# A change to a kernel

A Trainium2 kernel in raw Bass. Each change is traced through the code before it is run; then its result is given, and at the end why.

## The inputs

From the reference program:

~~~python
kernel_name = 'mk_sandwich_d1_jaxref_r4_4d6cee'
~~~

The reference program's inputs, by name, type and shape:

~~~text
L0_attn_x: float32 [8, 512, 256]
L0_attn_norm_w: float32 [256]
L0_attn_norm_b: float32 [256]
L0_attn_in_w: float32 [1024, 256]
L0_attn_in_b: float32 [1024]
L0_attn_conv_w: float32 [512, 1, 4]
L0_attn_conv_b: float32 [512]
L0_attn_xproj_w: float32 [33, 512]
L0_attn_A_log: float32 [16]
L0_attn_D: float32 [512]
L0_attn_out_w: float32 [256, 512]
L0_attn_out_b: float32 [256]
L0_ffn_n1_w: float32 [256]
L0_ffn_n2_w: float32 [256]
L0_ffn_wq: float32 [256, 256]
L0_ffn_wk: float32 [256, 256]
L0_ffn_wv: float32 [256, 256]
L0_ffn_wo: float32 [256, 256]
L0_ffn_qn_w: float32 [16]
L0_ffn_kn_w: float32 [16]
L0_ffn_gate_w: float32 [4, 256]
L0_ffn_e0_up: float32 [512, 256]
L0_ffn_e0_down: float32 [256, 512]
L0_ffn_e1_w1: float32 [512, 256]
L0_ffn_e1_w2: float32 [512, 256]
L0_ffn_e1_down: float32 [256, 512]
L0_ffn_e2_l1: float32 [512, 256]
L0_ffn_e2_l2: float32 [512, 512]
L0_ffn_e2_l3: float32 [512, 512]
L0_ffn_e2_l4: float32 [256, 512]
L0_ffn_e3_down: float32 [256, 256]
L0_ffn_e3_up: float32 [512, 256]
L0_ffn_e3_out: float32 [256, 512]
~~~

## The kernel

This version passes the check below. Parts that the changes do not touch are left out, as marked.

~~~python
from contextlib import ExitStack
import concourse.bass as bass
from concourse import mybir
F32 = mybir.dt.float32
F32R = mybir.dt.float32r
BF16 = mybir.dt.bfloat16
U32 = mybir.dt.uint32
I32 = mybir.dt.int32
ACT = mybir.ActivationFunctionType
ALU = mybir.AluOpType
AX = mybir.AxisListType
P = 128
EPS_LN = 1e-5
EPS_RMS = 1.1920929e-07
MASKED = -1e30
class Links:
    def __init__(self, eng, sem, per):
        self.eng, self.sem, self.per, self.base, self.k = eng, sem, per, 0, 0
    def batch(self, b):
        assert self.k in (0, self.per), (self.k, self.per)
        self.base, self.k = b * self.per, 0
    def __call__(self, ins):
        self.k += 1
        ins.then_inc(self.sem, 1)
        self.eng.wait_ge(self.sem, self.base + self.k)
class Banks:
    def __init__(self, tiles, full, moved, uses):
        self.tiles, self.full, self.moved = tiles, full, moved
        self.n = len(tiles)
        self.order = {} if isinstance(uses, int) else {name: n for n, name in enumerate(uses)}
# ... lines 31 to 53 left out
    def now_full(self, ins, use):
        ins.then_inc(self.full[self.at(use)[0]], 1)
    def now_moved(self, ins, use):
        ins.then_inc(self.moved[self.at(use)[0]], 1)
# ... lines 58 to 69 left out
def alone(eng, passed):
    eng.sem_inc(passed, 1)
def one(b):
    return slice(b, b + 1) if isinstance(b, int) else bass.ds(b, 1)
def of_batch(t, b):
    return t[b] if isinstance(b, int) else t[bass.ds(b, 1)].rearrange("b p i d -> (b p) i d")
def mixer_attention_experts(nc, d, scratch, out):
    B, T, D = d["x"].shape
    NT = T // P
    KC = D // P
    DI = d["out_w"].shape[1] * P
    IC = DI // P
    HD = 16
# ... lines 83 to 86 left out
    ZM = 64
    DO = D - ZM
# ... lines 89 to 92 left out
    x_dram, out_dram = (t.rearrange("b (i p) d -> b p i d", p=P) for t in (d["x"], out))
    x1_dram, xr_dram = (t.rearrange("b (i p) d -> b p i d", p=P) for t in scratch[0:2])
    q_dram, k_dram = scratch[2:4]
    with ExitStack() as ctx:
        def sem(name):
            return ctx.enter_context(nc.semaphore(name))
# ... lines 99 to 101 left out
        with ExitStack() as first:
# ... lines 103 to 112 left out
            wo = sb("wo", [P, KC, DO])
# ... lines 114 to 124 left out
            out_b = sb("out_b", [P, D])
# ... lines 126 to 134 left out
            mv = sb("mv", [P, NT, 2])
            mv1 = sb("mv1", [P, NT, 2])
            mvf = sb("mvf", [P, NT, 2])
            sm = sb("sm", [P, 8, NT])
            hz = sb("hz", [P, NT, D])
# ... lines 140 to 149 left out
            pt = sb("pt", [P, PTS, T])
            oTs = sb("oTs", [P, T])
            rc = sb("rc", [P, NT, 4])
            otok = sb("otok", [P, NT, D])
            oT = sb("oT", [P, KC, T])
            w_stage = pt[:, 0:8, :].rearrange("p s t -> p (s t)")
            win_f = w_stage[:, 0:KC * 2 * DI].rearrange("p (k n) -> p k n", k=KC)
# ... lines 157 to 168 stand in the diff
                return [f"{name}{i}" for slot in range(NPAIR * UNITS) for name in table for i in due(table, name, slot)]
            f_order, o_order = in_order(FRONT), in_order(ODD)
            fb = Banks(banks[0:3], [sem(f"front_full{i}") for i in range(3)],
                       [sem(f"front_moved{i}") for i in range(3)], f_order)
            ob = Banks(banks[3:4], [sem("o_full")], [sem("o_moved")], o_order)
            mx_bank, st_bank = banks[4:6], banks[6:8]
            mx_full, mx_read = sem("mx_full"), sem("mx_read")
            st_full, exp_done = sem("st_full"), sem("exp_done")
            w_loaded, consts, w_hi, bias_mm, w_ready = (
                sem(n) for n in ("w_loaded", "consts", "w_hi", "bias_mm", "w_ready"))
            x_loaded, x1_stored, xin_stored = sem("x_loaded"), sem("x1_stored"), sem("xin_stored")
            stats, scales, z_ready, z_hi = sem("stats"), sem("scales"), sem("z_ready"), sem("z_hi")
            conv_done, silu_done, p_ready, y_ready = (
                sem(n) for n in ("conv_done", "silu_done", "p_ready", "y_ready"))
            ub_ready, x1_ready, xin_ready, hz_ready = sem("ub_ready"), sem("x1_ready"), sem("xin_ready"), sem("hz_ready")
            h_hi, sq_summed, qk_normed, qk_hi = sem("h_hi"), sem("sq_summed"), sem("qk_normed"), sem("qk_hi")
            qk_out = [sem("qk_out0"), sem("qk_out1")]
            v_placed = sem("v_placed")
            stacked = [sem(f"stacked{i}") for i in range(SLOTS)]
            nm_ready = sem("nm_ready")
            rows = [sem("rows0"), sem("rows1")]
# ... lines 190 to 195 stand in the diff
                full, three, two, one = (3, 2, 1, 0) if descending else (0, 1, 2, 3)
                res = []
                for h in range(2):
                    res.append([(h, full, 0, w(full))])
                    res.append([(h, three, 0, w(three)), (h, one, w(three), w(one))])
                res.append([(0, two, 0, w(two)), (1, two, w(two), w(two))])
                return res
# ... lines 203 to 208 left out
            def all_turns(eng, turn):
                assert B > 4
# ... lines 211 to 213 left out
                with eng.Fori(1, B - 3) as a:
                    turn(a + 2, a - 1, a, a + 1, a + 1, a + 2)
                turn(B - 1, B - 4, B - 3, B - 2, B - 2, B - 1)
                turn(B, B - 3, B - 2, B - 1, B - 1, None)
                turn(B + 1, B - 2, B - 1, None, None, None)
                turn(B + 2, B - 1, None, None, None, None)
            def of_pair(att, nxt, pair):
# ... lines 221 to 226 stand in the diff
                @block.sync
                def _(sp):
                    for dst, src in ((win_f, d["in_w"]), (wqkv_f, d["wqkv"]), (wout[:], d["out_w"]),
                                     (wo[:], d["wo"]), (wc, d["xproj_w"][:, :, 1 + HD:1 + 2 * HD]),
                                     (vecs[:], d["vecs"]), (out_b[:], d["out_b"])):
                        sp.dma_start(dst, src).then_inc(w_loaded, 16)
                    def store_qk(t, b):
                        for c in range(4):
                            fb.wait_moved(sp, t, f"qt{c}")
                            alone(sp, passed)
                            for part in range(2):
                                if c < 2:
                                    dst = q_dram[one(b), :, part, :, c, :].rearrange("b r d t -> (b r) d t")
                                else:
                                    dst = k_dram[one(b), :, :, part, c - 2, :].rearrange("b r d t -> (b r) d t")
                                sp.dma_start(dst, qkT[:, c % 2, part, :].bitcast(F32)).then_inc(qk_out[c % 2], 16)
                    def stack(b, pair):
                        s = pair % SLOTS
                        if pair == 0:
                            sp.wait_ge(qk_out[0], 64 * b + 64)
                            sp.wait_ge(qk_out[1], 64 * b + 64)
                            alone(sp, passed)
                        if pair >= SLOTS or not is_first(b):
                            sp.wait_ge(st_full, b * PU + (pair - SLOTS + 1) * UNITS)
                            alone(sp, passed)
# ... lines 252 to 259 left out
                    def load_residual(t, b):
                        ob.wait_full(sp, t, "t-1")
                        alone(sp, passed)
                        sp.wait_ge(xin_stored, 16 * (b + 1))
                        alone(sp, passed)
                        sp.dma_start(otok[:], of_batch(xr_dram, b)).then_inc(res_loaded, 16)
                    def store_xr(t, b):
                        ob.wait_moved(sp, t, "wo-1")
                        alone(sp, passed)
                        sp.dma_start(of_batch(xr_dram, b), otok[:]).then_inc(xr_stored, 16)
                    def turn(t, tail, att, nxt, qkv, mix):
                        for p in range(NPAIR):
                            if p == 4 and qkv is not None and att is None:
                                store_qk(t, qkv)
                            if of_pair(att, nxt, p + 1) is not None:
                                max_rows(t, (p + 1) % NPAIR, p + 1)
                            if p == 4 and qkv is not None and att is not None:
                                store_qk(t, qkv)
                            if of_pair(att, nxt, p + 4) is not None:
                                stack(*of_pair(att, nxt, p + 4))
                            if p == 1 and tail is not None:
                                load_residual(t, tail)
                            if p == 2 and tail is not None:
                                store_xr(t, tail)
                    all_turns(sp, turn)
                    sp.wait_ge(xr_stored, 16 * B)
                @block.gpsimd
                def _(pool):
# ... lines 288 to 292 left out
                    nc.gpsimd.memset(xi[:], 0.0).then_inc(pool_pre, 1)
                    pool.wait_ge(pool_pre, 1)
                    nc.gpsimd.affine_select(out=ident[:], in_=ident[:], compare_op=ALU.not_equal, fill=1.0,
                                            base=0, pattern=[[-1, P]], channel_multiplier=1)
                    nc.gpsimd.affine_select(out=mask_q[:], in_=mask_q[:], compare_op=ALU.is_ge, fill=MASKED,
                                            base=0, pattern=[[-1, P]], channel_multiplier=1)
                    nc.gpsimd.affine_select(out=mask_k[:], in_=mask_k[:], compare_op=ALU.is_ge, fill=MASKED,
# ... lines 300 to 309 stand in the diff
                        link(tt(t, var, r0, ALU.mult))
                        link(tt(e, t, r0, ALU.mult))
                        alone(pool, passed)
# ... lines 313 to 338 stand in the diff
                        fb.wait_moved(pool, t - 1, "v1")
                        if tail is not None:
                            ob.wait_full(pool, t, "pv-0")
                        alone(pool, passed)
                        for i in range(NT):
                            last = nc.gpsimd.tensor_copy(v[:, i, :, 0:HD], v2[:, i, :].rearrange("p (h d) -> p h d", d=HD))
                        last.then_inc(v_placed, 1)
# ... lines 346 to 367 stand in the diff
                            last.then_inc(p_ready, 1)
                            pool.wait_ge(stats, b * 3 + 2)
# ... lines 370 to 383 stand in the diff
                @block.scalar
                def _(act):
                    activation, copy = nc.scalar.activation, ACT.Copy
                    for s in fb.moved + ob.moved:
                        act.sem_inc(s, 1)
                    act.sem_inc(exp_done, 2)
                    act.wait_ge(w_loaded, 16 * 7)
# ... lines 391 to 393 left out
                    def move_hi(t, use, dst, w, ready):
                        bank = fb.wait_full(act, t, use)
                        activation(dst, bank[:], copy, scale=w).then_inc(ready, 1)
                    def in_proj(t, m):
                        bank = fb.wait_full(act, t, f"in{m}")
                        dst = xi[:, m, 3:] if m < IC else sz[:, m - IC, :]
                        fb.now_moved(activation(dst, bank[:], ACT.Identity, bias=b_in[:, m:m + 1]), f"in{m}")
# ... lines 401 to 406 left out
                    def gate(t):
                        bank = fb.wait_full(act, t, "gate0")
                        fb.now_moved(activation(th[:], bank[:], ACT.Tanh, scale=0.5), "gate0")
                    def raw_and_squares(t, b, i):
                        bank = fb.wait_full(act, t, f"qk{i}")
                        activation(qk_raw[:, i, :], bank[:], copy)
                        act.wait_ge(sq_summed, b * NT + i + 1)
                        fb.now_moved(activation(sq[:, i % 2, :], bank[:], ACT.Square), f"qk{i}")
                    def qk_transposed(t, b, c):
                        if c >= 2 or not is_first(b):
                            act.wait_ge(qk_out[c % 2], b * 64 + (c // 2) * 32)
                        move_hi(t, f"qt{c}", qkT[:, c % 2, 0, :], at["qn_w"] if c < 2 else at["kn_w"], qk_hi)
                    def values(t, b, i):
                        bank = fb.wait_full(act, t, f"v{i}")
                        if i == 0 and not is_first(b):
                            act.wait_ge(v_placed, b)
                        fb.now_moved(activation(v2[:, i, :], bank[:, 0:D], copy), f"v{i}")
                    def minus_max(t, b, pair, slot_pair):
                        bank = ob.wait_full(act, t, f"mt{slot_pair - 1}")
                        if pair >= 2 or not is_first(b):
# ... lines 427 to 432 left out
                    def o_move(t, use, dst):
                        bank = ob.wait_full(act, t, use)
                        ob.now_moved(activation(dst, bank[:], copy), use)
                    def turn(t, tail, att, nxt, qkv, mix):
                        for slot in range(PU):
                            p, n = slot // UNITS, slot % UNITS
                            if att is not None:
                                exps(att, p, n)
                            if tail is not None:
                                if due(ODD, "pv-", slot):
                                    o_move(t, "pv-0", oTs[:])
                                for c in due(ODD, "t-", slot):
                                    o_move(t, f"t-{c}", oT[:, c, :])
                            if att is not None:
                                for g in due(ODD, "pv", slot):
                                    o_move(t, f"pv{g}", oTs[:])
                            if n == MT and of_pair(att, nxt, p + 1) is not None:
                                minus_max(t, *of_pair(att, nxt, p + 1), p + 1)
                            if mix is not None:
                                for c in due(FRONT, "zt", slot):
                                    move_hi(t, f"zt{c}", zT_h[:, c, :], at["norm_w"][:, c:c + 1], z_hi)
                                for m in due(FRONT, "in", slot):
                                    in_proj(t, m)
                            if qkv is not None:
                                for c in due(FRONT, "ht", slot):
                                    move_hi(t, f"ht{c}", zT_h[:, c, :], at["n1_w"][:, c:c + 1], h_hi)
                            if mix is not None and slot == SILU:
                                silus(t, mix)
                            if qkv is not None:
                                for i in due(FRONT, "qk", slot):
                                    raw_and_squares(t, qkv, i)
                            if mix is not None and due(FRONT, "gate", slot):
                                gate(t)
                            if qkv is not None:
                                for i in due(FRONT, "v", slot):
                                    values(t, qkv, i)
                                for c in due(FRONT, "qt", slot):
                                    qk_transposed(t, qkv, c)
# ... lines 471 to 477 stand in the diff
                    nc.vector.memset(qS[:].bitcast(F32), 0.0)
                    nc.vector.memset(kS[0:SR].bitcast(F32), 0.0)
                    nc.vector.memset(kS[SR:P].bitcast(F32), 1.0)
                    dve.wait_ge(w_loaded, 16 * 7)
                    ts(wout[:], wout[:], 0.5, None, op0=ALU.mult)
                    ts(d2[:], at["D"], 2.0, 1.0, op0=ALU.mult, op1=ALU.add)
                    ts(at["qn_w"], at["qn_w"], float(HD) ** -0.5, None, op0=ALU.mult)
                    nc.vector.tensor_reduce(gate_col[:], wc, AX.X, ALU.add).then_inc(dve_pre, 1)
                    dve.wait_ge(dve_pre, 1)
                    for c in range(IC):
                        ts(wgate[:, c, :], gate_col[:, c:c + 1].to_broadcast([P, P]), 1.0 / HD, None, op0=ALU.mult)
                    dve.wait_ge(w_hi, 1)
                    tt(win_l[:], win_f, win_h[:].bitcast(F32), ALU.subtract)
                    tt(wqkv_l[:], wqkv_f, wqkv_h[:].bitcast(F32), ALU.subtract)
                    dve.wait_ge(bias_mm, 1)
                    tt(b_in[:], mx_bank[0][:, 0:2 * IC], at["in_b"], ALU.add).then_inc(w_ready, 1)
                    def normed(dst, src, m_v, scale):
                        for i in range(NT):
# ... lines 496 to 502 stand in the diff
                        alone(dve, passed)
                        for i in range(NT):
                            last = nc.vector.bn_aggr(m_v[:, i, :], st6[:, i, :])
# ... lines 506 to 513 stand in the diff
                        bank = fb.wait_full(dve, t, use)
                        dve.wait_ge(ready, count)
                        fb.now_moved(stt(dst, bank[:], w, hi.bitcast(F32), ALU.mult, ALU.subtract), use)
                    def conv(t, step):
                        for m in range(IC):
                            j = step - m
                            if not 0 <= j < 4:
# ... lines 521 to 524 left out
                            if j == 0:
                                last = ts(xc[:, m, :], xi[:, m, 0:T], w, at["conv_b"][:, m:m + 1], op0=ALU.mult, op1=ALU.add)
                            else:
                                last = stt(xc[:, m, :], xi[:, m, j:j + T], w, xc[:, m, :], ALU.mult, ALU.add)
                        if step < IC + 2:
                            link(last)
                        else:
                            last.then_inc(conv_done, 1)
                    def y(t, b):
                        fb.wait_moved(dve, t, "gate0")
                        dve.wait_ge(p_ready, b + 1)
                        for c in range(IC):
                            last = stt(sz[:, c, :], th[:], d2[:, c:c + 1], sz[:, c, :], ALU.add, ALU.mult)
                        last.then_inc(y_ready, 1)
                    def mixer_out(t, b, k):
                        dve.wait_ge(ub_ready, b + 1)
                        bank = fb.wait_full(dve, t, f"out{k}")
                        fb.now_moved(tt(z[:, 2 * k:2 * k + 2, :], bank[:].rearrange("p (i d) -> p i d", d=D),
                                        u[:, 2 * k:2 * k + 2, :], ALU.add), f"out{k}")
# ... lines 544 to 563 stand in the diff
                                                AX.X, ALU.add).then_inc(sq_summed, 1)
                    def guess_rsqrt(b):
                        dve.wait_ge(sq_summed, b * NT + NT + 2)
                        qlink(ts(ms[:], ms[:], 1.0 / HD, EPS_RMS, op0=ALU.mult, op1=ALU.add))
                        qlink(ts(rqk[:].bitcast(I32), ms[:].bitcast(I32), -0.5, float(0x5f3759df), op0=ALU.mult, op1=ALU.add))
                    def newton(b, step):
                        qlink(tt(nt[:], rqk[:], rqk[:], ALU.mult))
                        qlink(stt(nt[:], nt[:], -0.5, ms[:], ALU.mult, ALU.mult))
                        qlink(stt(rqk[:], nt[:], 1.5, rqk[:], ALU.add, ALU.mult))
                    def scale_qk():
                        for i in range(NT):
                            a = qk_raw[:, i, :].rearrange("p (h d) -> p h d", d=HD)
                            last = tt(a, a, rqk[:, i * 2 * H:(i + 1) * 2 * H].unsqueeze(2).to_broadcast([P, 2 * H, HD]), ALU.mult)
# ... lines 577 to 588 left out
                    def minus_max(b, pair):
                        k, m = b * NPAIR + pair, mxs[:, pair % 2, :]
                        dve.wait_ge(mx_read, b * PU + (pair + 1) * UNITS + 2)
                        ts(nm[:, pair % 2, 0:8], m, -1.0, None, op0=ALU.mult).then_inc(nm_ready, 1)
# ... lines 593 to 595 left out
                    def o_norm(t, b, g, use):
                        bank = ob.wait_full(dve, t, use)[:].rearrange("p (i q e) -> p i q e", q=4, e=32)
                        if g == 0 and not is_first(b):
# ... lines 599 to 601 left out
                        for e in range(2):
                            pair = 2 * g + e
                            dst = otok[:].rearrange("p i (h f) -> p i h f", h=2)[:, :, :, HD * pair:HD * (pair + 1)]
                            last = tt(dst, bank[:, :, 2 * e:2 * e + 2, 0:HD],
                                      rc[:, :, 2 * e:2 * e + 2].unsqueeze(3).to_broadcast([P, NT, 2, HD]), ALU.mult)
                        ob.now_moved(last, use)
                    def wo_add(t, b, k):
                        bank = ob.wait_full(dve, t, f"wo-{k}")
                        dve.wait_ge(res_loaded, 16 * (b + 1))
                        dst = otok[:, 2 * k:2 * k + 2, ZM:]
                        ob.now_moved(tt(dst, bank[:, 0:2 * DO].rearrange("p (i d) -> p i d", d=DO), dst, ALU.add), f"wo-{k}")
# ... lines 613 to 618 stand in the diff
                            p, n = slot // UNITS, slot % UNITS
                            if of_pair(att, nxt, p + 2) is not None:
                                maxima(*of_pair(att, nxt, p + 2), n)
                                if n == 4:
                                    minus_max(*of_pair(att, nxt, p + 2))
                            if tail is not None:
                                if due(ODD, "ot-", slot):
                                    o_norm(t, tail, 3, "ot-0")
                                for k in due(ODD, "wo-", slot):
                                    wo_add(t, tail, k)
                            if att is not None:
# ... lines 630 to 637 stand in the diff
                                    move_lo(t, f"zt{c}", zT_l[:, c, :], zT_h[:, c, :], at["norm_w"][:, c:c + 1],
                                            z_hi, mix * KC + c + 1)
                            if qkv is not None:
                                for c in due(FRONT, "ht", slot):
                                    move_lo(t, f"ht{c}", zT_l[:, c, :], zT_h[:, c, :], at["n1_w"][:, c:c + 1],
                                            h_hi, qkv * KC + c + 1)
                                for i in due(FRONT, "qk", slot - 1):
                                    sum_squares(t, i)
                                if slot == GUESS:
                                    guess_rsqrt(qkv)
                                for k in range(3):
                                    if slot == (GUESS, *NEWTON)[k]:
                                        newton(qkv, k)
                                if slot == SCALE:
                                    scale_qk()
                                for c in due(FRONT, "qt", slot):
                                    w = at["qn_w"] if c < 2 else at["kn_w"]
                                    move_lo(t, f"qt{c}", qkT[:, c % 2, 1, :], qkT[:, c % 2, 0, :], w, qk_hi, qkv * 4 + c + 1)
                            if mix is not None:
                                step = slot - FRONT["in"][0] - 1
                                if 0 <= step < IC + 3:
                                    conv(t, step)
                                if slot == Y:
                                    y(t, mix)
                                for k in due(FRONT, "out", slot):
                                    mixer_out(t, mix, k)
                                if slot == STATS_OUT:
                                    out_stats(t)
                                if slot == X1:
                                    make_x1(mix)
                                if slot in (X1 + 1, X1 + 2):
                                    add_x1(mix, slot - X1 - 1)
                                if slot == X1 + 3:
                                    x1_stats(mix)
                                if slot == HZ:
                                    make_h(mix)
                    all_turns(dve, turn)
                @block.tensor
                def _(pe):
# ... lines 677 to 683 left out
                    def transposes(bank, sources):
                        for i, src in enumerate(sources):
                            last = nc.tensor.transpose(bank[:, i * P:(i + 1) * P], src, ident[:])
# ... lines 687 to 695 left out
                    def z_transposes(t, b, c, src, name, ready):
# ... lines 697 to 699 left out
                        fb.now_full(transposes(bank, [src[:, i, c * P:(c + 1) * P] for i in range(NT)]), f"{name}{c}")
                    def in_proj(t, m):
                        if m == 0:
                            for c in range(KC):
                                fb.wait_moved(pe, t, f"zt{c}")
# ... lines 705 to 708 left out
                    def gate(t, b):
# ... lines 710 to 729 left out
                    def qk(t, i):
                        if i == 0:
                            for c in range(KC):
                                fb.wait_moved(pe, t, f"ht{c}")
                        qkv_product(t, f"qk{i}", i, slice(0, 2 * D))
                    def qk_transposes(t, b, c):
                        if c == 0:
                            pe.wait_ge(qk_normed, b + 1)
                        bank = fb.wait_free(pe, t, f"qt{c}")
                        fb.now_full(transposes(bank, [qk_raw[:, i, c * P:(c + 1) * P] for i in range(NT)]), f"qt{c}")
# ... lines 740 to 775 left out
                    def o_back(t, pv, use):
                        ob.wait_moved(pe, t, pv)
                        bank = ob.wait_free(pe, t, use)
                        ob.now_full(transposes(bank, [oTs[:, i * P:(i + 1) * P] for i in range(NT)]), use)
                    def o_transposed(t, c):
                        if c == 0:
                            ob.wait_moved(pe, t, "ot-0")
                        bank = ob.wait_free(pe, t, f"t-{c}")
                        ob.now_full(transposes(bank, [otok[:, i, c * P:(c + 1) * P] for i in range(NT)]), f"t-{c}")
                    def o_proj(t, k):
# ... lines 786 to 788 left out
                        bank = ob.wait_free(pe, t, f"wo-{k}")
                        for i in range(2):
                            tok = slice((2 * k + i) * P, (2 * k + i + 1) * P)
                            for c in range(KC):
                                last = mm(bank[:, i * DO:(i + 1) * DO], oT[:, c, tok], wo[:, c, :], start=(c == 0), stop=(c == KC - 1))
                        ob.now_full(last, f"wo-{k}")
                    def turn(t, tail, att, nxt, qkv, mix):
                        fb.start(pe, t)
                        ob.start(pe, t)
                        for slot in range(PU):
                            p, n = slot // UNITS, slot % UNITS
                            if att is not None:
                                scores(att, p, n)
                            if of_pair(att, nxt, p + 2) is not None:
                                scores_for_max(*of_pair(att, nxt, p + 2), n)
                            if tail is not None:
                                if due(ODD, "pv-", slot):
                                    values_summed(t, tail, 3, "pv-0")
                                if due(ODD, "ot-", slot):
                                    o_back(t, "pv-0", "ot-0")
                                for c in due(ODD, "t-", slot):
                                    o_transposed(t, c)
                                for k in due(ODD, "wo-", slot):
                                    o_proj(t, k)
                            if att is not None:
                                for g in due(ODD, "pv", slot):
                                    values_summed(t, att, g, f"pv{g}")
                                for g in due(ODD, "ot", slot):
                                    o_back(t, f"pv{g}", f"ot{g}")
                            if n == MT and of_pair(att, nxt, p + 1) is not None:
                                max_transposed(t, *of_pair(att, nxt, p + 1), p + 1)
                            if mix is not None:
                                for c in due(FRONT, "zt", slot):
                                    z_transposes(t, mix, c, z, "zt", z_ready)
                                for m in due(FRONT, "in", slot):
                                    in_proj(t, m)
                            if qkv is not None:
                                for c in due(FRONT, "ht", slot):
                                    z_transposes(t, qkv, c, hz, "ht", hz_ready)
                                for i in due(FRONT, "qk", slot):
                                    qk(t, i)
                            if mix is not None and due(FRONT, "gate", slot):
                                gate(t, mix)
                            if qkv is not None:
                                for i in due(FRONT, "v", slot):
                                    qkv_product(t, f"v{i}", i, slice(2 * D, 3 * D))
                                for c in due(FRONT, "qt", slot):
                                    qk_transposes(t, qkv, c)
                            if mix is not None:
                                for k in due(FRONT, "out", slot):
                                    out_proj(t, mix, k)
# ... lines 840 to 842 left out
        experts(nc, ctx, d, banks, x1_dram, xr_dram, out_dram)
def experts(nc, ctx, d, banks, x1_dram, xr_dram, out_dram):
    B, _, NT, D = out_dram.shape
    T = NT * P
    KC = D // P
    HC = d["e0_down"].shape[1]
    DO = d["e0_down"].shape[2]
    ZM = D - DO
    E = 4
# ... lines 852 to 854 left out
    def sem(name):
        return ctx.enter_context(nc.semaphore(name))
# ... lines 857 to 883 left out
    st6, mvf = sb("st6_f", [P, NT, 6]), sb("mv_f", [P, NT, 2])
# ... lines 885 to 896 left out
    UB = Banks(banks[0:4], [sem(f"up_full{i}") for i in range(4)], [sem(f"up_moved{i}") for i in range(4)],
               2 + len(up_units))
    DB = Banks(banks[4:7], [sem(f"down_full{i}") for i in range(3)], [sem(f"down_moved{i}") for i in range(3)], 9)
    down_order = [0, 1, 3, 2]
    D_USE = {(e, k): 1 + 2 * n + k for n, e in enumerate(down_order) for k in range(2)}
    w_in = [sem(f"w_in{i}") for i in range(len(UPS))]
    w2_loaded, consts2, w_hi2, w_lo2 = sem("w2_loaded"), sem("consts2"), sem("w_hi2"), sem("w_lo2")
    x_in = [sem("x_in0"), sem("x_in1")]
    sq_in, rms_scale, xz_ready, xf_hi = sem("sq_in"), sem("rms_scale"), sem("xz_ready"), sem("xf_hi")
    exact_ready, lo_ready = sem("exact_ready"), sem("lo_ready")
    shifted, ex_ready = sem("shifted"), sem("ex_ready")
    f_stats, f_scale, out_ready = sem("f_stats"), sem("f_scale"), sem("out_ready")
    stored = [sem("stored0"), sem("stored1")]
    dve2, pool_e1, pool_ef = sem("dve2"), sem("pool_e1"), sem("pool_ef")
    passed2 = sem("passed2")
    SPLITS = 2 * HC + KC
    def each_batch(eng, turn):
        with eng.Fori(0, B // 2 - 1) as k:
            turn(2 * k, 2 * k + 1, 0)
            turn(2 * k + 1, 2 * k + 2, 1)
        turn(B - 2, B - 1, 0)
        turn(B - 1, None, 1)
    with nc.Block() as block:
        @block.sync
        def _(sp):
            for n, s in zip(UPS, w_in):
                sp.dma_start(stage[n], d[n]).then_inc(s, 16)
            for dst, src in [(down[n][:], d[n]) for n in DOWNS] + [(gate_w[:], d["gate_w"]), (n2_w[:], d["n2_w"])]:
                sp.dma_start(dst, src).then_inc(w2_loaded, 16)
            def load(b, par):
                sp.dma_start(xr[:, par, :, :], of_batch(xr_dram, b)).then_inc(x_in[par], 16)
                sp.dma_start(x1[:, par, :, :], of_batch(x1_dram, b)).then_inc(x_in[par], 16)
            load(0, 0)
            load(1, 1)
            with sp.Fori(0, B // 2 - 1) as k:
                for par in range(2):
                    b = 2 * k + par
                    sp.wait_ge(out_ready, b + 1)
                    alone(sp, passed2)
                    sp.dma_start(of_batch(out_dram, b), x1[:, par, :, :]).then_inc(stored[par], 16)
                    sp.wait_ge(stored[par], 16 * k + 16)
                    alone(sp, passed2)
                    load(b + 2, par)
            for par in range(2):
                sp.wait_ge(out_ready, B - 2 + par + 1)
                sp.dma_start(of_batch(out_dram, B - 2 + par), x1[:, par, :, :]).then_inc(stored[par], 16)
            for par in range(2):
                sp.wait_ge(stored[par], 16 * (B // 2))
# ... lines 945 to 947 left out
        def _(pool):
# ... lines 949 to 954 left out
            tt, ts = nc.gpsimd.tensor_tensor, nc.gpsimd.tensor_scalar
            def head(b):
                pool.wait_ge(sq_in, b + 1)
                alone(pool, passed2)
                ts(e1[:], ssx[:], 1.0 / D, EPS_RMS, op0=ALU.mult, op1=ALU.add).then_inc(pool_e1, 1)
                pool.wait_ge(pool_e1, b + 1)
                tt(r2[:], e1[:], minus_half[:], ALU.pow).then_inc(rms_scale, 1)
            def turn(b, nxt, par):
# ... lines 963 to 965 left out
                alone(pool, passed2)
                ts(ef[:], mvf[:, :, 1], EPS_LN, None, op0=ALU.add).then_inc(pool_ef, 1)
                pool.wait_ge(pool_ef, b + 1)
                tt(rf[:], ef[:], minus_half[:], ALU.pow).then_inc(f_scale, 1)
# ... lines 970 to 972 left out
        def _(act):
# ... lines 974 to 976 left out
            def head(b, par):
                wait_loaded(act, b, par)
                for i in range(NT):
                    ins = activation(xz[:, i, :], xr[:, par, i, :], ACT.Square, accum_out=ssx[:, i:i + 1])
                ins.then_inc(sq_in, 1)
            def move_xf_hi(b):
                for c in range(KC):
                    t = UB.wait_full(act, b, c)
                    activation(xf[0][:, c, :], t[:], copy, scale=n2_w[:, c:c + 1]).then_inc(xf_hi, 1)
# ... lines 986 to 1021 left out
        def _(dve):
            tt, ts, stt = nc.vector.tensor_tensor, nc.vector.tensor_scalar, nc.vector.scalar_tensor_tensor
            reduce = nc.vector.tensor_reduce
            link = Links(dve, dve2, 16)
            dve.sem_inc(lo_ready, 2)
            def head(b, par):
                dve.wait_ge(rms_scale, b + 1)
                wait_loaded(dve, b, par)
                for i in range(NT):
                    last = ts(xz[:, i, :], xr[:, par, i, :], r2[:, i:i + 1], None, op0=ALU.mult)
# ... lines 1032 to 1040 left out
            def logits(b):
                t = DB.wait_full(dve, b, 0)
                nc.vector.memset(lg[:], 0.0)
                ins = nc.vector.tensor_copy(raw[:], t[:, 0:NT * E].rearrange("p (i e) -> p i e", e=E))
                DB.now_moved(ins, 0)
                DB.wait_moved(dve, b, 0)
                link(tt(finite[:], raw[:], raw[:], ALU.is_equal))
                alone(dve, passed2)
                link(nc.vector.copy_predicated(lg[:], finite[:], raw[:]))
                link(ts(lg[:], lg[:], LARGEST, -LARGEST, op0=ALU.min, op1=ALU.max))
                link(reduce(m1[:], lg[:], AX.X, ALU.max))
                tt(dl[:], lg[:], wide(m1[:]), ALU.subtract).then_inc(shifted, 1)
            def choose(b):
                dve.wait_ge(ex_ready, b + 1)
                link(reduce(s1[:], ex[:], AX.X, ALU.add))
                link(nc.vector.reciprocal(i1[:], s1[:]))
                link(tt(pr[:], ex[:], wide(i1[:]), ALU.mult))
                for e in range(E):
                    if e > 0:
                        last = tt(beats[:, :, e, 0:e], pr[:, :, 0:e], pr[:, :, e:e + 1].to_broadcast([P, NT, e]), ALU.is_ge)
# ... lines 1061 to 1092 left out
            def last_norm(b, par):
# ... lines 1094 to 1106 left out
                tt(x1[:, par, :, :], x1[:, par, :, :], xr[:, par, :, :], ALU.add).then_inc(out_ready, 1)
# ... lines 1108 to 1123 left out
            for n, name in enumerate(UPS):
                dve.wait_ge(w_hi2, n + 1)
                tt(up_l[name][:], stage[name], up_h[name][:].bitcast(F32), ALU.subtract).then_inc(w_lo2, 1)
# ... lines 1127 to 1130 left out
        def _(pe):
# ... lines 1132 to 1139 left out
            def gate(b):
# ... lines 1141 to 1190 left out
def kernel(**inputs):
# ... lines 1192 to 1222 left out
    scratch = [nc.dram_tensor(n, shape, F32, kind="Internal").ap() for n in ("x1_dram", "xr_dram")]
    heads = (shape[0], 8, 2, 16, 2, shape[1]), (shape[0], 8, 16, 2, 2, shape[1])
    scratch += [nc.dram_tensor(n, s, F32, kind="Internal").ap() for n, s in zip(("q_dram", "k_dram"), heads)]
# ... lines 1226 to 1229 left out
~~~

## The check

Each version is built for the chip and then run in the instruction-level simulator with its race detector on. The run must end, and the outputs must be finite and agree with the reference within bounds. A version can fail by a data race, a semaphore race, a deadlock, NaN or inf, wrong values, a read of memory that it has not written, or a refusal by the build. The simulator fills memory that was never written with NaN and refuses most reads of bytes that still belong to an earlier tile.

## Change 1, to the kernel above

~~~diff
--- before.py
+++ after.py
@@ -157,12 +157,12 @@
             wqkv_f = w_stage[:, KC * 2 * DI:KC * 2 * DI + KC * 3 * D].rearrange("p (k n) -> p k n", k=KC)
             wc = pt[:, 8:8 + IC * HD // T + 1, :].rearrange("p s t -> p (s t)")[:, 0:IC * HD].rearrange("p (c d) -> p c d", c=IC)
             MT = 0
-            FRONT = {"zt": [5, 5], "in": [7, 8, 9, 10, 11, 12, 13, 14], "ht": [15, 15], "qk": [16, 16, 16, 17],
-                     "gate": [18], "v": [19, 19, 20, 20], "qt": [22, 22, 23, 23], "out": [24, 26]}
-            ODD = {"pv-": [1], "ot-": [3], "t-": [6, 8], "wo-": [11, 13], "pv": [16, 23, 33], "ot": [18, 28, 38],
+            FRONT = {"zt": [1, 1], "in": [3, 4, 5, 6, 7, 8, 9, 10], "ht": [12, 12], "qk": [14, 14, 14, 15],
+                     "gate": [16], "v": [17, 17, 18, 18], "qt": [21, 21, 22, 22], "out": [20, 23]}
+            ODD = {"pv-": [2], "ot-": [4], "t-": [6, 8], "wo-": [11, 13], "pv": [14, 24, 33], "ot": [17, 27, 37],
                    "mt": [UNITS * p + MT for p in range(NPAIR)]}
-            STATS, NORM, SILU, Y, STATS_OUT, X1, HZ = 1, 4, 15, 22, 27, 29, 34
-            GUESS, NEWTON, SCALE = 18, (19, 20), 21
+            NORM, SILU, Y, STATS_OUT, X1, HZ, STATS = 0, 13, 18, 24, 26, 33, 37
+            GUESS, NEWTON, SCALE = 16, (17, 17), 19
             def due(table, name, slot):
                 return [i for i, s in enumerate(table[name]) if s == slot]
             def in_order(table):
@@ -190,6 +190,7 @@
             o_sums, res_loaded, xr_stored = sem("o_sums"), sem("res_loaded"), sem("xr_stored")
             dve_mix, dve_qk, dve_pre = sem("dve_mix"), sem("dve_qk"), sem("dve_pre")
             pool_mix, pool_pre = sem("pool_mix"), sem("pool_pre")
+            pool_x, pool_u, dve_x = sem("pool_x"), sem("pool_u"), sem("dve_x")
             passed = sem("passed")
             def units(descending):
                 w = (lambda i: (i + 1) * P) if descending else (lambda j: (NT - j) * P)
@@ -221,6 +222,8 @@
                 if pair < NPAIR:
                     return None if att is None else (att, pair)
                 return None if nxt is None else (nxt, pair - NPAIR)
+            def has_next(b):
+                return not isinstance(b, int) or b < B - 1
             def is_first(b):
                 return isinstance(b, int) and b == 0
             with nc.Block() as block:
@@ -300,10 +303,10 @@
                                             base=0, pattern=[[1, P]], channel_multiplier=-1).then_inc(pool_pre, 1)
                     pool.wait_ge(pool_pre, 2)
                     nc.gpsimd.tensor_copy(ident16[:], ident[:]).then_inc(consts, 1)
-                    link = Links(pool, pool_mix, 14)
+                    link, xlink, ulink = Links(pool, pool_mix, 7), Links(pool, pool_x, 6), Links(pool, pool_u, 1)
                     tt, ts = nc.gpsimd.tensor_tensor, nc.gpsimd.tensor_scalar
                     half = minus_half
-                    def two_norms(m_v, r0, rs, eps_out):
+                    def two_norms(link, m_v, r0, rs, eps_out):
                         var, e, t = m_v[:, :, 1], sm[:, 6, :], sm[:, 7, :]
                         link(ts(e, var, EPS_LN, None, op0=ALU.add))
                         link(tt(r0, e, half[:, 0:NT], ALU.pow))
@@ -313,26 +316,29 @@
                         link(ts(t, e, eps_out, None, op0=ALU.add))
                         link(tt(e, t, half[:, 0:NT], ALU.pow))
                         tt(rs, e, r0, ALU.mult).then_inc(scales, 1)
-                    def normed(m_v, scale):
+                    def normed(dst, src, m_v, scale):
                         for i in range(NT):
-                            last = ts(u[:, i, :], x[:, i, :], m_v[:, i, 0:1], sm[:, scale, i:i + 1],
+                            last = ts(dst[:, i, :], src[:, i, :], m_v[:, i, 0:1], sm[:, scale, i:i + 1],
                                       op0=ALU.subtract, op1=ALU.mult)
                         return last
                     def load_x(b):
                         if not is_first(b):
-                            pool.wait_ge(hz_ready, b)
+                            pool.wait_ge(x1_ready, b)
                             alone(pool, passed)
+                        pool.dma_start(x[:], of_batch(x_dram, b)).then_inc(x_loaded, 16)
+                    def scales_of_x(b):
+                        pool.wait_ge(stats, b * 3 + 1)
+                        alone(pool, passed)
+                        two_norms(xlink, mv, sm[:, 0, :], sm[:, 1, :], EPS_LN)
+                    def make_u(b):
+                        if not is_first(b):
                             pool.wait_ge(x1_stored, 16 * b)
                             alone(pool, passed)
-                        pool.dma_start(x[:], of_batch(x_dram, b)).then_inc(x_loaded, 16)
-                    def store_x1(b):
-                        pool.wait_ge(x1_ready, b + 1)
-                        alone(pool, passed)
-                        pool.dma_start(of_batch(x1_dram, b), x[:]).then_inc(x1_stored, 16)
-                    def store_xin(b):
-                        pool.wait_ge(xin_ready, b + 1)
-                        alone(pool, passed)
-                        pool.dma_start(of_batch(xr_dram, b), u[:]).then_inc(xin_stored, 16)
+                        ulink.batch(b)
+                        ulink(normed(u, x, mv, 0))
+                        for i in range(NT):
+                            last = tt(u[:, i, :], u[:, i, :], out_b[:], ALU.add)
+                        last.then_inc(ub_ready, 1)
                     def place_v(t, b, tail):
                         fb.wait_moved(pool, t - 1, "v3")
                         fb.wait_moved(pool, t - 1, "v2")
@@ -346,22 +352,15 @@
                     def turn(t, tail, att, nxt, qkv, mix):
                         if is_first(mix):
                             load_x(mix)
+                            xlink.batch(mix)
+                            scales_of_x(mix)
+                        if mix is not None:
+                            make_u(mix)
+                        if att is not None:
+                            place_v(t, att, tail)
                         if mix is not None:
                             b = mix
                             link.batch(b)
-                            pool.wait_ge(stats, b * 3 + 1)
-                            alone(pool, passed)
-                            two_norms(mv, sm[:, 0, :], sm[:, 1, :], EPS_LN)
-                            if not is_first(b):
-                                pool.wait_ge(xin_stored, 16 * b)
-                                alone(pool, passed)
-                            link(normed(mv, 0))
-                            for i in range(NT):
-                                last = tt(u[:, i, :], u[:, i, :], out_b[:], ALU.add)
-                            last.then_inc(ub_ready, 1)
-                        if att is not None:
-                            place_v(t, att, tail)
-                        if mix is not None:
                             pool.wait_ge(silu_done, b + 1)
                             for c in range(IC):
                                 last = tt(sz[:, c, :], sz[:, c, :], xc[:, c, :], ALU.mult)
@@ -370,14 +369,19 @@
                             alone(pool, passed)
                             link(ts(sm[:, 6, :], mvf[:, :, 1], EPS_LN, None, op0=ALU.add))
                             tt(sm[:, 2, :], sm[:, 6, :], half[:, 0:NT], ALU.pow).then_inc(scales, 1)
+                            if has_next(b):
+                                load_x(b + 1)
                             pool.wait_ge(stats, b * 3 + 3)
                             alone(pool, passed)
-                            two_norms(mv1, sm[:, 3, :], sm[:, 4, :], EPS_RMS)
-                            normed(mv1, 3).then_inc(xin_ready, 1)
-                            store_x1(b)
-                            store_xin(b)
-                            if not (isinstance(b, int) and b == B - 1):
-                                load_x(b + 1)
+                            two_norms(link, mv1, sm[:, 3, :], sm[:, 4, :], EPS_RMS)
+                            normed(z, u, mv1, 3).then_inc(xin_ready, 1)
+                            pool.dma_start(of_batch(x1_dram, b), u[:]).then_inc(x1_stored, 16)
+                            pool.wait_ge(xin_ready, b + 1)
+                            alone(pool, passed)
+                            pool.dma_start(of_batch(xr_dram, b), z[:]).then_inc(xin_stored, 16)
+                            if has_next(b):
+                                xlink.batch(b + 1)
+                                scales_of_x(b + 1)
                     all_turns(pool, turn)
                     pool.wait_ge(x1_stored, 16 * B)
                     pool.wait_ge(xin_stored, 16 * B)
@@ -471,7 +475,8 @@
                     all_turns(act, turn)
                 @block.vector
                 def _(dve):
-                    link, qlink = Links(dve, dve_mix, 3 + 6 + 1), Links(dve, dve_qk, 11)
+                    link, qlink = Links(dve, dve_mix, 2 + 6 + 1), Links(dve, dve_qk, 11)
+                    xlink = Links(dve, dve_x, 1)
                     tt, ts, stt = nc.vector.tensor_tensor, nc.vector.tensor_scalar, nc.vector.scalar_tensor_tensor
                     dve.sem_inc(mx_read, 2)
                     dve.sem_inc(sq_summed, 2)
@@ -496,7 +501,7 @@
                             last = ts(dst[:, i, :], src[:, i, :], m_v[:, i, 0:1], sm[:, scale, i:i + 1],
                                       op0=ALU.subtract, op1=ALU.mult)
                         return last
-                    def row_stats(src, m_v):
+                    def row_stats(link, src, m_v):
                         for i in range(NT):
                             last = nc.vector.bn_stats(st6[:, i, :], src[:, i, :])
                         link(last)
@@ -506,8 +511,11 @@
                         last.then_inc(stats, 1)
                     def norm_in(b):
                         dve.wait_ge(x_loaded, 16 * (b + 1))
-                        row_stats(x, mv)
+                        xlink.batch(b)
+                        row_stats(xlink, x, mv)
                     def make_z(b):
+                        if not is_first(b):
+                            dve.wait_ge(xin_stored, 16 * b)
                         dve.wait_ge(scales, b * 3 + 1)
                         normed(z, x, mv, 1).then_inc(z_ready, 1)
                     def move_lo(t, use, dst, hi, w, ready, count):
@@ -544,20 +552,20 @@
                     def out_stats(t):
                         fb.wait_moved(dve, t, "out0")
                         fb.wait_moved(dve, t, "out1")
-                        row_stats(z, mvf)
+                        row_stats(link, z, mvf)
                     def make_x1(b):
                         dve.wait_ge(scales, b * 3 + 2)
                         link(normed(z, z, mvf, 2))
                     def add_x1(b, i):
-                        ins = tt(x[:, 2 * i:2 * i + 2, :], x[:, 2 * i:2 * i + 2, :], z[:, 2 * i:2 * i + 2, :], ALU.add)
+                        ins = tt(u[:, 2 * i:2 * i + 2, :], x[:, 2 * i:2 * i + 2, :], z[:, 2 * i:2 * i + 2, :], ALU.add)
                         if i == 1:
                             ins.then_inc(x1_ready, 1)
                     def x1_stats(b):
                         dve.wait_ge(x1_ready, b + 1)
-                        row_stats(x, mv1)
+                        row_stats(link, u, mv1)
                     def make_h(b):
                         dve.wait_ge(scales, b * 3 + 3)
-                        normed(hz, x, mv1, 4).then_inc(hz_ready, 1)
+                        normed(hz, u, mv1, 4).then_inc(hz_ready, 1)
                     def sum_squares(t, i):
                         fb.wait_moved(dve, t, f"qk{i}")
                         nc.vector.tensor_reduce(ms[:, i * 2 * H:(i + 1) * 2 * H], sq[:, i % 2, :].rearrange("p (h d) -> p h d", d=HD),
@@ -613,6 +621,8 @@
                     def turn(t, tail, att, nxt, qkv, mix):
                         if mix is not None:
                             link.batch(mix)
+                        if is_first(mix):
+                            norm_in(mix)
                         if qkv is not None:
                             qlink.batch(qkv)
                         for slot in range(PU):
@@ -630,8 +640,8 @@
                                 for g in due(ODD, "ot", slot):
                                     o_norm(t, att, g, f"ot{g}")
                             if mix is not None:
-                                if slot == STATS:
-                                    norm_in(mix)
+                                if slot == STATS and has_next(mix):
+                                    norm_in(mix + 1)
                                 if slot == NORM:
                                     make_z(mix)
                                 for c in due(FRONT, "zt", slot):
~~~

### Trace

1. Hunks in order.
 - FRONT, ODD and the slot constants move. `out0` (20) now precedes `qt`, and STATS becomes 37. This touches front banks 0-2 and the one odd bank.
 - Three semaphores appear: `pool_x`, `pool_u`, `dve_x`. `has_next` is new.
 - Pool: `Links` sizes are 7, 6 and 1; `normed` takes dst and src; `load_x` waits on `x1_ready`; `scales_of_x` and `make_u` are split out; both stores are inlined, from `u` and `z`.
 - Pool turn: `make_u`, then `place_v`, gating, scales, load of b+1, second norms, stores, scales of b+1.
 - DVE: `link` is 9 and `xlink` is 1. `make_z` waits on `xin_stored`. x1 is written to `u`, and `u` feeds `x1_stats` and `make_h`. `norm_in(mix + 1)` runs at slot 37, and `norm_in(0)` before the slots.

2. Link counts.
 - `two_norms` links e, r0, t, e, t, e: 6. Old Pool total: 6 + 1 (u) + 1 (mvf) + 6 = 14. New `link`: 1 + 6 = 7; `xlink`: 6; `ulink`: 1.
 - DVE: `in` has 8 entries, so IC = 4. Conv steps 0..6 link steps 0..5, which is 6. Adding `out_stats`, `make_x1` and `x1_stats` gives 9; `norm_in` uses `xlink`, 1.
 - On Pool the `xlink` batches are 0, then 1, 2, 3 in the first turns, `a+3` in the loop up to B-1, and none in turn B-1. The `batch` assertion sees k = 0 or per each time.

3. Can `stats` or `scales` be met by the wrong increment?
 - For b = 0, `norm_in(0)` gives stats 1 and Pool gives scales 1. `make_z(0)` waits for 1, `out_stats` gives 2, scales 2, `x1_stats` (slot 29) gives 3, scales 3, and `make_h` (33) waits for 3.
 - Then `norm_in(1)` (37) gives stats 4, and `scales_of_x(1)` waits for 3*1+1 = 4 and gives scales 4. `make_z(1)` waits for 4.
 - Stats 4 cannot arrive before Pool has passed its wait for 3, since `make_h` needs scales 3 first. A middle batch b gives 3b+4 likewise. At B-1 both sides skip through `has_next`. The sequence alternates strictly.

4. Buffer `x`. `load_x(b+1)` waits `x1_ready >= b+1`, raised by `add_x1` i=1. Are all readers of the old bytes done?
 - `norm_in`, `make_z` and the first half of `add_x1` precede on DVE, whose queue the Trainium skill's PSUM page calls strict FIFO.
 - The Pool reader `make_u` is linked, and `mixer_out` waited `ub_ready` before `add_x1`.
 - `make_h`, `x1_stats` and the x1 store now read `u`, so the dropped `hz_ready` and `x1_stored` waits guard nothing in `x`.

5. Buffer `u`. `make_u(b+1)` waits `x1_stored >= 16(b+1)`. Does anything hold it behind `make_h(b)` on DVE?
 - Before `make_u(b+1)`, Pool waited for stats 3b+4. That increment comes from `bn_aggr` at slot 37, issued after `make_h` (33) and after `dve.wait_ge` of the `bn_stats` link. This is the ordering.
 - The Pool read in `normed(z, u, mv1, 3)` is finished by the `xin_ready` wait. `mixer_out` reads precede `add_x1` writes, and between them `out_stats` waits on DVE until `out0` and `out1` are moved. The out_b addition is fenced by `ulink` and `ub_ready`.

6. Buffer `z`. Pool writes it after stats 3b+3. `x1_stats` first waited on `x1_ready`, after both `add_x1` reads of z. The xr DMA waits on `xin_ready`. `make_z(b+1)` waits `xin_stored >= 16(b+1)`, the full increment the skill's DMA page requires. PE read z at slot 1, and `mixer_out` follows those products. Store b+1 follows `make_z(b+1)`, so two xr stores never share the count in flight.

7. Small tiles.
 - `mv` is rewritten at slot 37: `make_u(b)` was finished by `ub_ready`, and `make_z(b)` is earlier on DVE than the `bn_stats` whose link is waited for before `bn_aggr`.
 - `sm` 0 and 1 are rewritten after stats 3b+4. `sm` 6 and 7 have their last reader behind scales 3b+3, which `make_h` waits for before slot 37. `make_u` reads `sm` 0, whose pow was waited by `xlink`.
 - `st6`: the earlier `bn_aggr` finished before scales 3b+3.

8. Front order. Positions: zt 0-1, in 2-9, ht 10-11, qk 12-15, gate 16, v 17-20, out0 21, qt 22-25, out1 26. 27 uses over three banks gives 9 each.
 - PE, ACT and DVE issue by slot, then zt, in, ht, qk, gate, v, qt, out: the table's order.
 - out0 takes bank 0 after v1, qt0 bank 1 after v2, qt2 bank 0 after out0 and qt3 bank 1 after qt0. Each predecessor is moved at an earlier slot or by an earlier move in the same slot.
 - How skipped uses are padded is in left-out lines of `Banks`.

9. Tight data slots.
 - `in0` (3) follows zt (1); conv m starts at slot m+4, after in m. SILU (13) follows conv's end (10); gate 16, Y 18, out0 20.
 - qk2 on ACT (14) waits for the sum of qk0 on DVE (15). Before that sum DVE needs only `maxima` of slot 15, which PE issues ahead of qk3. PE's `mt3` needs pv0 moved, which ACT does before its qk work. There is no cycle.
 - Sums finish at 16, where GUESS runs later in the same slot; Newton runs at 16, 17, 17, scale 19, qt 21. ACT qt2 (22) waits for SP's store of qt0, and SP needs only `mt4` (20) and qt0 moved.

10. Odd bank: 2, 4, 6, 8, 11, 13, 14, 17, 24, 27, 33, 37 never meet a multiple of 5.
 - pv0, pv1 and pv2 follow the last exps of their pairs (9, 19, 29), and the tail's pv- is at 2. Each `ot` precedes the next `pv`, so `oTs` is free.
 - The longest life of a `pt` entry was slots 0 to 16; now it is 0 to 14 and 10 to 24. The exact waits in `exps` are left out.

11. Could the Pool order hang?
 - The turn ends on stats from DVE 37, which needs x loaded, and that needs only `x1_ready` (slot 28). `make_u` then needs the x1 DMA issued earlier. `place_v` needs pv-0 full at slot 2, and PE reaches it without this turn's `place_v`.
 - `make_z` at slot 0 needs the xr DMA and scales, both issued in the previous Pool turn. Turn 0 starts with `load_x(0)` while DVE waits for it. No cycle appears.

12. Weighing. No fault was found. The riskiest new access is `make_u(b+1)` overwriting `u` while `make_h(b)` could read it; `norm_in(mix + 1)` at STATS = 37, followed by `pool.wait_ge(stats, b * 3 + 1)`, closes it. Doubt remains in the unseen bank padding and `exps` waits. The forecast is a pass.

Verdict before the run: it passes the check (chance of passing: 80 in 100).

### Result

The version passed the check.

## Why change 1 passed

A near version failed with a data race:

~~~text
RaceCondition: Single-core race (core 0)
READ(u) without proper synchronization with prior op WRITE(u) which is Pool instruction #172, but this READ is only synchronized with Pool instructions through #170.
Prior Instruction I-796 :  PL TensorScalarPtr out=[dt.float32@u_set:[[1024, 128], [1, 256]]] in=[dt.float32@x_sb_set:[[1024, 128], [1, 256]], dt.float32@mv_set:[[8, 128], [1, 1]], dt.float32@sm_set:[[32, 128], [1, 1]]] op0=AluOpType.subtract reverse0=False op1=AluOpType.mult reverse1=False apply_transpose=False is_tensor_scalar_addr=False is_scalar_tensor_tensor=False is_tensor_tensor_scan=False negate_second_output=False 
[cut]
~~~

From that version to this one:

~~~diff
--- before.py
+++ after.py
@@ -191,5 +191,5 @@
             dve_mix, dve_qk, dve_pre = sem("dve_mix"), sem("dve_qk"), sem("dve_pre")
             pool_mix, pool_pre = sem("pool_mix"), sem("pool_pre")
-            pool_x, dve_x = sem("pool_x"), sem("dve_x")
+            pool_x, pool_u, dve_x = sem("pool_x"), sem("pool_u"), sem("dve_x")
             passed = sem("passed")
             def units(descending):
@@ -304,5 +304,5 @@
                     pool.wait_ge(pool_pre, 2)
                     nc.gpsimd.tensor_copy(ident16[:], ident[:]).then_inc(consts, 1)
-                    link, xlink = Links(pool, pool_mix, 7), Links(pool, pool_x, 7)
+                    link, xlink, ulink = Links(pool, pool_mix, 7), Links(pool, pool_x, 6), Links(pool, pool_u, 1)
                     tt, ts = nc.gpsimd.tensor_tensor, nc.gpsimd.tensor_scalar
                     half = minus_half
@@ -335,5 +335,6 @@
                             pool.wait_ge(x1_stored, 16 * b)
                             alone(pool, passed)
-                        xlink(normed(u, x, mv, 0))
+                        ulink.batch(b)
+                        ulink(normed(u, x, mv, 0))
                         for i in range(NT):
                             last = tt(u[:, i, :], u[:, i, :], out_b[:], ALU.add)
~~~

The easy place to break is the count that `make_u` waits on inside `eng.Fori`. `Links` keeps `base` and `k` as Python state. A `batch` call made in one turn is frozen into the next turn's code when that code is built.

In the near version `make_u` was the seventh link of `xlink`. Its base came from `xlink.batch(b + 1)` at the end of the previous turn. Entering the loop body (mix = a + 2), that base was the constant 3 * 7 = 21, so the wait was for 28. That is right for a = 1 (mix 3). For a = 2 (mix 4) the write of `u` brings the count to 35, and a wait for 28 is already met.

The message fits this: a READ of `u` is not ordered after Pool instruction #172, a subtract/multiply from `x_sb` with `mv` and `sm` into `u`. The reader's line is cut, and is likely the `out_b` add.

Here `ulink.batch(b)` stands directly before `ulink(normed(u, x, mv, 0))`, so the base is the loop expression and the wait is for b + 1. `xlink` is back to 6, with `batch` beside `scales_of_x` at each call. The rule comes from the code of `Links`; the message shows the missing order.

The trace in hindsight. The forecast was right, but the deciding risk was only half met. Step 2 checked the `Links` totals (7, 6, 1, and 9 on DVE) and the `batch` assertion. The near version's 7 would pass that test too, since k is again 0 or per.

Step 5 names "fenced by `ulink` and `ub_ready`" without asking which turn sets the base. Step 12 ranks `make_h` against `make_u` as riskiest, a different pair, soundly closed by the wait on `stats`.

The leading turns in step 2, the padding of skipped bank uses in step 8, SP's `mt4` need in step 9 and the `exps` waits in step 10 rest on left-out lines. The pass settles the bank and `exps` doubts for the simulator only; the chip was not run.

To carry over. When a change moves a counted wait to another turn of a `Fori` pipeline, check that its `batch` call is made in the same traced turn with that turn's loop expression. A matching link total does not show this.
